# A change to a kernel

A Trainium2 kernel in raw Bass. Each change is traced through the code before it is run; then its result is given, and at the end why.

## The inputs

From the reference program:

~~~python
kernel_name = 'mk_dlrm_tower_d1_rec_r8_2fca9b'
~~~

The reference program's inputs, by name, type and shape:

~~~text
dense_ctx: float32 [512, 16]
ids: int32 [512, 32]
tbl_0: float32 [12500, 256]
tbl_1: float32 [1000, 256]
tbl_2: float32 [1000, 256]
tbl_3: float32 [1250, 256]
tbl_4: float32 [12500, 256]
tbl_5: float32 [12500, 256]
tbl_6: float32 [12500, 256]
tbl_7: float32 [1000, 256]
tbl_8: float32 [12500, 256]
tbl_9: float32 [1000, 256]
tbl_10: float32 [1250, 256]
tbl_11: float32 [1250, 256]
tbl_12: float32 [1000, 256]
tbl_13: float32 [1250, 256]
tbl_14: float32 [1000, 256]
tbl_15: float32 [1000, 256]
tbl_16: float32 [12500, 256]
tbl_17: float32 [1250, 256]
tbl_18: float32 [12500, 256]
tbl_19: float32 [1250, 256]
tbl_20: float32 [12500, 256]
tbl_21: float32 [1250, 256]
tbl_22: float32 [1250, 256]
tbl_23: float32 [1000, 256]
tbl_24: float32 [1000, 256]
tbl_25: float32 [1250, 256]
tbl_26: float32 [1250, 256]
tbl_27: float32 [1250, 256]
tbl_28: float32 [1250, 256]
tbl_29: float32 [1250, 256]
tbl_30: float32 [1000, 256]
tbl_31: float32 [1000, 256]
W_top1: float32 [512, 512]
b_top1: float32 [512]
W_top2: float32 [512, 256]
b_top2: float32 [256]
W_top3: float32 [256, 1]
~~~

## The kernel

This version passes the check below.

~~~python
from contextlib import ExitStack
import concourse.bass as bass
from concourse import mybir
F32 = mybir.dt.float32
I32 = mybir.dt.int32
U8 = mybir.dt.uint8
ALU = mybir.AluOpType
ACT = mybir.ActivationFunctionType
P = 128
FIELDS = 32
QUADS = P // FIELDS
BATCH = 512
DIM = 256
CHUNKS = DIM // P
GROUPS = BATCH // QUADS
SLOTS = FIELDS // QUADS
H1 = 512
H2 = 256
N1 = H1 // P
N2 = H2 // P
DENSE = 16
ROW_BYTES = DIM * 4
BLOCK = 128
BLOCKS = BATCH // BLOCK
BLOCK_GROUPS = BLOCK // QUADS
HOTS = (0, 4, 4, 2)
HOT = max(HOTS)
HOT_CHUNKS = 8
HOT_BATCH = BATCH - BLOCK
UNIT = tuple((l, b) for b in range(BLOCKS - 1) for l in range(HOT - HOTS[b + 1], HOT))
UNITS = len(UNIT)
UNIT_STEPS = HOT_CHUNKS * CHUNKS
MASKS = 3
COLD = tuple(FIELDS - hot for hot in HOTS)
OWN = tuple(QUADS * cold for cold in COLD)
BLOCK_FETCHES = tuple(BLOCK_GROUPS - hot for hot in HOTS)
FIRST_FETCH = tuple(sum(BLOCK_FETCHES[:b]) for b in range(BLOCKS))
FETCHES = sum(BLOCK_FETCHES)
PAIRS = FETCHES // 2
RING = 24
PARTS = tuple((BLOCK_GROUPS * b + first, BLOCK_GROUPS * b + end) for b in range(BLOCKS)
              for first, end in (((0, 16), (16, 32)) if b < BLOCKS - 1 else
                                 ((0, 8), (8, 16), (16, 24), (24, 32))))
SET = 32
SETS = BLOCK // SET
FIRST_SET = len(PARTS) - SETS
HALF = FIELDS // 2
FOURS = HALF // QUADS
PACKED = FOURS + 1
ALONE = ((3, 15, 0), (2, 11, 60))
MOVED = ((1, 7, 20, 0), (0, 3, 24, 1))
DENSE_ALONE = 104
MOVES = len(ALONE) + len(MOVED)
SINGLE = (43, 83, 109)
SP_ROWS = 320
ACT_ROWS = P * len(SINGLE) - SP_ROWS
ACT_ROW_PAIRS = range(10, 42)
LOAD = 32
GATHERED = tuple(n for n in range(FETCHES) if n not in SINGLE)
FIRST_IDLE_PASSES = (26, 36)
SET_AT = {52: 0, 55: 1}
SUM_AT = {56: 0, 57: 1}
def block_of(fetch):
    return max(b for b in range(BLOCKS) if fetch >= FIRST_FETCH[b])
def group_of(fetch):
    b = block_of(fetch)
    return BLOCK_GROUPS * b + fetch - FIRST_FETCH[b]
def groups_by(pair):
    fetch = 2 * pair + 2
    return group_of(fetch) if fetch < FETCHES else GROUPS
def last_pair(b):
    return (FIRST_FETCH[b] + BLOCK_FETCHES[b]) // 2 - 1
def dots_by_pair():
    at = {}
    for part, (_, end) in enumerate(PARTS[:-1]):
        ready = next(pair for pair in range(PAIRS) if groups_by(pair) >= end)
        if part >= FIRST_SET:
            first, pieces = ready + 1, ((0, 4), (4, 8))
        elif end == BLOCK_GROUPS * (BLOCKS - 1):
            first, pieces = ready + 2, ((0, 4), (4, 8))
        else:
            first, pieces = ready + 2, ((0, 2), (2, 4), (4, 6), (6, 8))
        for i, piece in enumerate(pieces):
            at.setdefault(first + i, []).append((part, piece))
    return at
DOTS_AT = dots_by_pair()
MOVE_AT = {**{21 + n: ((0, n),) for n in range(MOVES)}, **{35 + n: ((1, n),) for n in range(MOVES)},
           47: ((2, 0), (2, 1)), 48: ((2, 2), (2, 3))}
def mlp_stages():
    at = {}
    for n in range(2 * N1):
        at.setdefault(26 + n, []).append(("h1", 0, n // 2, n % 2, 2))
    for m in range(N2):
        at.setdefault(35 + m, []).append(("h2", 0, m))
    at.setdefault(38, []).append(("y", 0))
    for n in range(N1):
        at.setdefault(40 + n, []).append(("h1", 1, n // 2, n % 2, 2))
    for m in range(2, N1):
        at.setdefault(42 + m, []).append(("h1", 1, m, 0, 1))
    for m in range(N2):
        at.setdefault(47, []).append(("h2", 1, m))
    at.setdefault(49, []).append(("y", 1))
    for m in range(N1):
        at.setdefault(49 + m, []).append(("h1", 2, m, 0, 1))
    for m in range(N2):
        at.setdefault(54, []).append(("h2", 2, m))
    at.setdefault(55, []).append(("y", 2))
    return at
MLP_AT = mlp_stages()
def lookups_by_pair():
    at = {}
    pair = 1
    for unit in range(UNITS):
        first = 0
        for steps in (5, 5, 6) if unit in (0, 1, 2, 7) else (3, 3, 3, 3, 4) if unit > 7 else (4, 4, 4, 4):
            at[pair] = (unit, first, first + steps)
            first += steps
            pair += 1
    return at
LOOKUP_AT = lookups_by_pair()
UNIT_END = {unit: pair for pair, (unit, _, end) in LOOKUP_AT.items() if end == UNIT_STEPS}
FIRST_USE = {l: min(n for n, (table, _) in enumerate(UNIT) if table == l) for l, _ in UNIT}
UNIT_START = {unit: pair for pair, (unit, first, _) in LOOKUP_AT.items() if first == 0}
LOAD_AT = {1: ("table", 1, 0), 2: ("table", 1, 1), 4: ("table", 2, 0), 5: ("table", 2, 1), 6: ("ids", 1),
           7: ("table", 3, 0), 8: ("table", 3, 1), 9: ("ids", 2),
           **{10 + n: ("w1_packed", n) for n in range(PACKED)}, 16: ("w2",),
           **{24 + n: ("w1", n) for n in range(SLOTS)}}
def tower_kernel(nc, ids, single_ids, hot_ids, hot_tables, tables, dense, w1, w1_packed, w2, vectors, y):
    with ExitStack() as ctx:
        def sb(name, shape, dt=F32):
            return ctx.enter_context(nc.sbuf_tensor(name, shape, dt))
        def psum(name, shape):
            return ctx.enter_context(nc.psum_tensor(name, shape, F32))
        def sem(name):
            return ctx.enter_context(nc.semaphore(name))
        ids_sb = sb("ids_sb", [P, 2, FETCHES], I32)
        idx = sb("idx", [P, FETCHES], I32)
        ident = sb("ident", [P, P])
        rows = sb("rows", [P, RING, DIM])
        single_sb = sb("single_sb", [1, 2, SP_ROWS + ACT_ROWS], I32)
        row_at = sb("row_at", [1, SP_ROWS + ACT_ROWS], I32)
        single_rows = sb("single_rows", [P, len(SINGLE), DIM])
        hot_ids_sb = sb("hot_ids_sb", [P, BLOCKS - 1, HOT, BLOCK], I32)
        hot_number_i = sb("hot_number_i", [P, HOT_CHUNKS], I32)
        hot_number = sb("hot_number", [P, HOT_CHUNKS])
        hot_sb = sb("hot_sb", [P, HOT, HOT_CHUNKS, DIM])
        mask = sb("mask", [P, MASKS, HOT_CHUNKS, BLOCK])
        hot_xt = sb("hot_xt", [P, CHUNKS, HOT_BATCH, HOT])
        xt = sb("xt", [P, 2, CHUNKS, 2, QUADS, FIELDS])
        last_xt = sb("last_xt", [P, BLOCKS - 1, CHUNKS, HOT, QUADS, FIELDS])
        z = sb("z", [P, SLOTS, BATCH])
        z_alone = sb("z_alone", [P, BATCH - BLOCK])
        w1_sb = sb("w1_sb", [P, SLOTS, H1])
        w1_packed_sb = sb("w1_packed_sb", [P, PACKED, H1])
        w2_sb = sb("w2_sb", [P, N1, H2])
        vec_sb = sb("vec_sb", [P, N1 + 2 * N2])
        h1 = sb("h1", [P, N1, BLOCK])
        sums = sb("sums", [P, SETS, H1])
        adder = sb("adder", [P, SET])
        h2 = sb("h2", [P, N2, BLOCK])
        y_row = sb("y_row", [1, BATCH])
        single_u8 = single_rows[:].bitcast(U8)
        tables_u8 = tables.rearrange("r d -> (r d)").bitcast(U8)
        b1 = vec_sb[:, 0:N1]
        b2 = vec_sb[:, N1:N1 + N2]
        w3 = vec_sb[:, N1 + N2:N1 + 2 * N2]
        xt_ps = psum("xt_ps", [P, 2, CHUNKS, 2, P])
        gram_ps = psum("gram_ps", [P, 3, 16, FIELDS])
        hot_ps = psum("hot_ps", [P, 4, BLOCK])
        act_ps = psum("act_ps", [P, 4, BLOCK])
        dve_ps = psum("dve_ps", [P, 4, BLOCK])
        h1_ps = [act_ps[:, 0, :], dve_ps[:, 0, :], act_ps[:, 1, :], dve_ps[:, 1, :]]
        h2_ps = [act_ps[:, 2, :], dve_ps[:, 2, :]]
        y_ps = dve_ps[0:1, 3, :]
        hot_bank = hot_ps[:].rearrange("p a b -> p (a b)")
        last_ps = [xt_ps[:, PAIRS % 2, 0, 0, :], hot_ps[:, 0, :]]
        last_shared_ps = [xt_ps[:, PAIRS % 2, 0:1, 0:1, OWN[-1]:P], hot_ps[:, 0:1, OWN[-1]:P].unsqueeze(1)]
        last_banks = [gram_ps[:, n].rearrange("p a b -> p (a b)")[:, 0:H1 // 2]
                      for n in ((len(PARTS) - 2) % 3, (len(PARTS) - 3) % 3)]
        ids_loaded = sem("ids_loaded")
        single_loaded = sem("single_loaded")
        hot_ids_loaded = [sem(f"hot_ids_loaded_{n}") for n in range(BLOCKS - 1)]
        hot_loaded = [[sem(f"hot_loaded_{l}_{n}") for n in range(2)] for l in range(HOT)]
        dense_loaded = sem("dense_loaded")
        w1_loaded = sem("w1_loaded")
        w1_packed_loaded = sem("w1_packed_loaded")
        z_zeroed = sem("z_zeroed")
        dense_alone_loaded = sem("dense_alone_loaded")
        moved = [sem(f"moved_{b}") for b in range(BLOCKS - 1)]
        w2_loaded = sem("w2_loaded")
        vec_loaded = sem("vec_loaded")
        idx_ready = sem("idx_ready")
        row_summed = sem("row_summed")
        row_at_ready = sem("row_at_ready")
        ident_zeroed = sem("ident_zeroed")
        ident_ready = sem("ident_ready")
        numbered = sem("numbered")
        number_ready = sem("number_ready")
        mask_ready = sem("mask_ready")
        looked_up = sem("looked_up")
        hot_copied = sem("hot_copied")
        rows_landed = [sem(f"rows_landed_{n}") for n in range(RING)]
        single_landed = [sem(f"single_landed_{n}") for n in range(len(SINGLE))]
        transposed = sem("transposed")
        xt_ready = sem("xt_ready")
        xt_last_dve = sem("xt_last_dve")
        xt_last_act = sem("xt_last_act")
        hot_placed = sem("hot_placed")
        hot_placed_last = sem("hot_placed_last")
        gram_done = sem("gram_done")
        adder_ready = sem("adder_ready")
        set_done = sem("set_done")
        set_copied = sem("set_copied")
        last_set_done = sem("last_set_done")
        last_set_act = sem("last_set_act")
        last_set_dve = sem("last_set_dve")
        z_dve = sem("z_dve")
        z_act = sem("z_act")
        h1_done = sem("h1_done")
        h1_act = sem("h1_act")
        h1_dve = sem("h1_dve")
        h2_done = sem("h2_done")
        h2_act = sem("h2_act")
        h2_dve = sem("h2_dve")
        y_done = sem("y_done")
        y_copied = sem("y_copied")
        y_stored = sem("y_stored")
        z_by_quad = z[:].rearrange("p s (g q) -> p q g s", q=QUADS)
        def copy_dots(copy, quads, part, piece):
            first, end = PARTS[part]
            for q, jq in [(q, jq) for q in quads for jq in range(QUADS)][piece[0]:piece[1]]:
                if first < BLOCK_GROUPS * (BLOCKS - 1):
                    last = copy(
                        z_by_quad[FIELDS * jq:FIELDS * (jq + 1), q, first:end, :].rearrange(
                            "p g (h s) -> p g h s", s=FOURS),
                        gram_ps[FIELDS * q:FIELDS * (q + 1), part % 3, 0:end - first, :].rearrange(
                            "p g (h j s) -> p j g h s", j=QUADS, s=FOURS)[:, jq])
                    continue
                lo = 1 if jq == 0 else 0
                last = copy(
                    z_by_quad[FIELDS * jq:FIELDS * (jq + 1), q, first:end, lo:SLOTS],
                    gram_ps[FIELDS * q:FIELDS * (q + 1), part % 3, 0:end - first, SLOTS * jq + lo:SLOTS * (jq + 1)])
            return last
        def copy_own(copy, pair, places):
            bank = pair % 2
            if block_of(2 * pair) == 0:
                return copy(xt[:, bank, :, places].rearrange("p k l q f -> p (k l q f)"),
                            xt_ps[:, bank, :, places].rearrange("p k l r -> p (k l r)"))
            b = block_of(2 * pair)
            return copy(xt[:, bank, :, places].rearrange("p k l q f -> p (k l) q f")[:, :, :, 0:COLD[b]],
                        xt_ps[:, bank, :, places, 0:OWN[b]].rearrange("p k l (q f) -> p (k l) q f", q=QUADS))
        def copy_shared(copy, fetch, ps, chunks, count):
            b = block_of(fetch)
            field = fetch - FIRST_FETCH[b]
            to = last_xt[:, b - 1, chunks, 0:HOTS[b]].rearrange("p k g q f -> p k (g q) f")
            return copy(to[:, :, :, field:field + count].rearrange("p k s f -> p k f s"), ps)
        def place_hot(copy, pair):
            s = QUADS * group_of(2 * pair) - BLOCK
            b = block_of(2 * pair)
            return copy(xt[:, pair % 2].rearrange("p k l q f -> p k (l q) f")[:, :, :, COLD[b]:FIELDS],
                        hot_xt[:, :, s:s + 2 * QUADS, HOT - HOTS[b]:HOT])
        def place_hot_last(copy, b):
            s = BLOCK * b - QUADS * HOTS[b]
            return copy(last_xt[:, b - 1, :, 0:HOTS[b]].rearrange("p k g q f -> p k (g q) f")[:, :, :, COLD[b]:FIELDS],
                        hot_xt[:, :, s:s + QUADS * HOTS[b], HOT - HOTS[b]:HOT])
        def fetch_rows(engine, kind, lo, hi):
            _, starts = nc.values_load_multi_w_load_instructions(
                row_at[:, lo:hi], engines=[kind], min_val=0, max_val=(tables.shape[0] - 1) * ROW_BYTES,
                skip_runtime_bounds_check_because="each DMA checks its own address against the table's end")
            for n, start in enumerate(starts):
                at, p = divmod(lo + n, P)
                yield engine.dma_start(single_u8[p:p + 1, at, :], tables_u8[bass.ds(start, ROW_BYTES)]
                                       ).then_inc(single_landed[at], 16)
        block = ctx.enter_context(nc.Block())
        @block.sync
        def _(sp):
            sp.dma_start(ids_sb[:], ids).then_inc(ids_loaded, 16)
            sp.dma_start(single_sb[:], single_ids).then_inc(single_loaded, 16)
            sp.wait_ge(row_at_ready, 1)
            for lo in range(0, SP_ROWS, LOAD):
                for _ in fetch_rows(sp, mybir.EngineType.SP, lo, min(lo + LOAD, SP_ROWS)):
                    pass
            sp.wait_ge(y_copied, BLOCKS)
            sp.dma_start(y.rearrange("b o -> o b"), y_row[:]).then_inc(y_stored, 16)
            sp.wait_ge(y_stored, 16)
        @block.gpsimd
        def _(pool):
            nc.gpsimd.iota(hot_number_i[:], pattern=[[1, HOT_CHUNKS]], base=0,
                           channel_multiplier=HOT_CHUNKS).then_inc(numbered, 1)
            nc.gpsimd.memset(ident[:], 0.0).then_inc(ident_zeroed, 1)
            pool.wait_ge(ident_zeroed, 1)
            nc.gpsimd.affine_select(out=ident[:], in_=ident[:], compare_op=ALU.not_equal, fill=1.0,
                                    base=0, pattern=[[-1, P]], channel_multiplier=1).then_inc(ident_ready, 1)
            pool.wait_ge(idx_ready, 1)
            for n, fetch in enumerate(GATHERED):
                if n == RING:
                    pool.wait_ge(idx_ready, 2)
                if n >= RING:
                    pool.wait_ge(transposed, GATHERED[n - RING] + 1)
                pool.indirect_dma_start(rows[:, n % RING, :], None, tables,
                                        bass.IndirectOffsetOnAxis(idx[:, fetch:fetch + 1], 0)
                                        ).then_inc(rows_landed[n % RING], 16)
        @block.tensor
        def _(pe):
            def fetched(fetch):
                if fetch in SINGLE:
                    n = SINGLE.index(fetch)
                    pe.wait_ge(single_landed[n], 16 * P)
                    return single_rows[:, n, :]
                n = GATHERED.index(fetch)
                pe.wait_ge(rows_landed[n % RING], 16 * (n // RING + 1))
                return rows[:, n % RING, :]
            def transpose_fetch(fetch):
                x = fetched(fetch)
                for k in range(CHUNKS):
                    last = nc.tensor.transpose(xt_ps[:, fetch // 2 % 2, k, fetch % 2, :], x[:, P * k:P * (k + 1)],
                                               ident[:])
                last.then_inc(transposed, 1)
            def gram_group(g, group_xt):
                part = max(n for n in range(len(PARTS)) if g >= PARTS[n][0])
                at = g - PARTS[part][0]
                if at == 0 and part >= 3:
                    pe.wait_ge(z_dve, part - 2)
                    pe.wait_ge(z_act, part - 2)
                for k in range(CHUNKS):
                    for q in range(QUADS):
                        x = group_xt[:, k, q, :]
                        last = nc.tensor.matmul(gram_ps[FIELDS * q:FIELDS * (q + 1), part % 3, at, :],
                                                x, x, start=(k == 0), stop=(k == CHUNKS - 1))
                last.then_inc(gram_done, 1)
            def gram_fetch(fetch):
                gram_group(group_of(fetch), xt[:, fetch // 2 % 2, :, fetch % 2])
            def gram_last(b):
                pe.wait_ge(hot_placed_last, b)
                for n in range(HOTS[b]):
                    gram_group(BLOCK_GROUPS * (b + 1) - HOTS[b] + n, last_xt[:, b - 1, :, n])
            def wait_placed(pair):
                if block_of(2 * pair) > 0:
                    pe.wait_ge(hot_placed, pair - last_pair(0))
            def gram_pair(pair):
                pe.wait_ge(xt_ready, pair + 1)
                wait_placed(pair)
                for place in range(2):
                    gram_fetch(2 * pair + place)
                b = block_of(2 * pair)
                if b and pair == last_pair(b):
                    gram_last(b)
            def look_up(unit, first, end):
                l, b = UNIT[unit]
                for step in range(first, end):
                    k, c = divmod(step, HOT_CHUNKS)
                    if step == 0:
                        pe.wait_ge(mask_ready, unit + 1)
                        if unit:
                            pe.wait_ge(hot_copied, unit)
                    if unit == FIRST_USE[l] and k == 0 and c % (HOT_CHUNKS // 2) == 0:
                        pe.wait_ge(hot_loaded[l][2 * c // HOT_CHUNKS], 16)
                    last = nc.tensor.matmul(hot_ps[:, k, :], hot_sb[:, l, c, P * k:P * (k + 1)],
                                            mask[:, unit % MASKS, c, :],
                                            start=(c == 0), stop=(c == HOT_CHUNKS - 1))
                if end == UNIT_STEPS:
                    last.then_inc(looked_up, 1)
            def idle(passes):
                for _ in range(passes):
                    nc.tensor.transpose(hot_ps[:, 0, :], ident[:], ident[:])
            def h1_part(b, m, n, count):
                if n == 0:
                    if m == 0 and b:
                        pe.wait_ge(h2_act, b)
                    elif m == 1 and b:
                        pe.wait_ge(y_copied, b)
                    elif m >= 2:
                        pe.wait_ge(h1_dve if m % 2 else h1_act, 2 * b + 1)
                if n == 0 and m == 0:
                    parts = sum(end <= BLOCK_GROUPS * (b + 1) for _, end in PARTS)
                    pe.wait_ge(z_dve, parts)
                    pe.wait_ge(z_act, parts)
                    if b == 0:
                        pe.wait_ge(dense_alone_loaded, 16)
                        pe.wait_ge(w1_packed_loaded, 16 * PACKED)
                    pe.wait_ge(moved[b], 16 * MOVES)
                middle = PACKED - PACKED // count
                for s in range(middle * n, PACKED if n == count - 1 else middle):
                    samples = slice(BLOCK * b, BLOCK * (b + 1))
                    last = nc.tensor.matmul(h1_ps[m], w1_packed_sb[:, s, P * m:P * (m + 1)],
                                            z[:, FOURS + s, samples] if s < FOURS else z_alone[:, samples],
                                            start=(s == 0), stop=(s == PACKED - 1))
                if n == count - 1:
                    last.then_inc(h1_done, 1)
            def multiply_set(n, ps, features):
                if n == 0:
                    pe.wait_ge(dense_loaded, 16)
                    pe.wait_ge(w1_loaded, 16 * SLOTS)
                pe.wait_ge(z_dve, FIRST_SET + n + 1)
                pe.wait_ge(z_act, FIRST_SET + n + 1)
                first = BLOCK * (BLOCKS - 1) + SET * n
                for s in range(SLOTS):
                    q = s % QUADS
                    last = nc.tensor.matmul(ps[SET * q:SET * (q + 1), :], z[:, s, first:first + SET],
                                            w1_sb[:, s, features], start=(s < QUADS), stop=(s >= QUADS))
                return last
            def first_sets(n):
                if n:
                    pe.wait_ge(set_copied, n)
                multiply_set(n, hot_bank, slice(0, H1)).then_inc(set_done, 1)
            def add_set(n, m):
                return nc.tensor.matmul(h1_ps[m][:, SET * n:SET * (n + 1)], sums[:, n, P * m:P * (m + 1)], adder[:])
            def add_first_set(n):
                pe.wait_ge(h2_act, BLOCKS - 1)
                pe.wait_ge(y_copied, BLOCKS - 1)
                pe.wait_ge(adder_ready, 1)
                pe.wait_ge(set_copied, n + 1)
                for m in range(N1):
                    add_set(n, m)
            def h2_part(b, m):
                if b == 0:
                    pe.wait_ge(w2_loaded, 16)
                pe.wait_ge(h1_act, 2 * b + 2)
                for k in (0, 2, 1, 3):
                    if m == 0 and k % 2:
                        pe.wait_ge(h1_dve, 2 * b + k // 2 + 1)
                    last = nc.tensor.matmul(h2_ps[m], w2_sb[:, k, P * m:P * (m + 1)],
                                            h1[:, k, :], start=(k == 0), stop=(k == N1 - 1))
                last.then_inc(h2_done, 1)
            def y_all(b):
                if b == 0:
                    pe.wait_ge(vec_loaded, 16)
                pe.wait_ge(h2_dve, b + 1)
                for m in reversed(range(N2)):
                    if m == 0:
                        pe.wait_ge(h2_act, b + 1)
                    last = nc.tensor.matmul(y_ps, w3[:, m:m + 1], h2[:, m, :],
                                            start=(m == N2 - 1), stop=(m == 0))
                last.then_inc(y_done, 1)
            def mlp_at(pair):
                for kind, *what in MLP_AT.get(pair, ()):
                    if kind == "h1":
                        h1_part(*what)
                    elif kind == "h2":
                        h2_part(*what)
                    else:
                        y_all(*what)
            pe.wait_ge(ident_ready, 1)
            idle(FIRST_IDLE_PASSES[0])
            for place in range(2):
                transpose_fetch(place)
            idle(FIRST_IDLE_PASSES[1])
            for pair in range(1, PAIRS - 1):
                for place in range(2):
                    transpose_fetch(2 * pair + place)
                gram_pair(pair - 1)
                if pair in LOOKUP_AT:
                    look_up(*LOOKUP_AT[pair])
                mlp_at(pair)
                if pair in SET_AT:
                    first_sets(SET_AT[pair])
                if pair in SUM_AT:
                    add_first_set(SUM_AT[pair])
            gram_pair(PAIRS - 2)
            transpose_fetch(FETCHES - 2)
            x = fetched(FETCHES - 1)
            for k in range(CHUNKS):
                last = nc.tensor.transpose(last_ps[k], x[:, P * k:P * (k + 1)], ident[:])
            last.then_inc(transposed, 1)
            pe.wait_ge(xt_ready, PAIRS)
            wait_placed(PAIRS - 1)
            gram_fetch(FETCHES - 2)
            pe.wait_ge(xt_last_dve, 1)
            pe.wait_ge(xt_last_act, 1)
            gram_fetch(FETCHES - 1)
            gram_last(BLOCKS - 1)
            first_sets(SETS - 2)
            for n, ps in enumerate(last_banks):
                multiply_set(SETS - 1, ps, slice(H1 // 2 * n, H1 // 2 * (n + 1))).then_inc(last_set_done, 1)
            add_first_set(SETS - 2)
            pe.wait_ge(last_set_dve, 1)
            add_set(SETS - 1, 0)
            pe.wait_ge(last_set_act, 1)
            add_set(SETS - 1, 2).then_inc(h1_done, 2)
            add_set(SETS - 1, 1)
            add_set(SETS - 1, 3).then_inc(h1_done, 2)
            b = BLOCKS - 1
            for m in range(N2):
                h2_part(b, m)
            y_all(b)
        def last_own(copy, k):
            return copy(xt[:, (PAIRS - 1) % 2, k, 1, :, 0:COLD[-1]],
                        last_ps[k][:, 0:OWN[-1]].rearrange("p (q f) -> p q f", q=QUADS))
        def last_shared(copy, k):
            return copy_shared(copy, FETCHES - 1, last_shared_ps[k], slice(k, k + 1), 1)
        @block.vector
        def _(dve):
            dve.wait_ge(ids_loaded, 16)
            for lo, hi in ((0, RING + 1), (RING + 1, FETCHES)):
                nc.vector.tensor_tensor(idx[:, lo:hi], ids_sb[:, 0, lo:hi], ids_sb[:, 1, lo:hi],
                                        ALU.add).then_inc(idx_ready, 1)
            dve.wait_ge(single_loaded, 16)
            nc.vector.tensor_tensor(row_at[:], single_sb[:, 0, :], single_sb[:, 1, :],
                                    ALU.add).then_inc(row_summed, 1)
            dve.wait_ge(row_summed, 1)
            nc.vector.tensor_scalar(row_at[:], row_at[:], ROW_BYTES, None, ALU.mult).then_inc(row_at_ready, 1)
            nc.vector.memset(z_alone[:], 0.0).then_inc(z_zeroed, 1)
            dve.wait_ge(numbered, 1)
            nc.vector.tensor_copy(hot_number[:], hot_number_i[:]).then_inc(number_ready, 1)
            def make_mask(unit):
                l, b = UNIT[unit]
                if unit == 0:
                    dve.wait_ge(number_ready, 1)
                if unit == 0 or b != UNIT[unit - 1][1]:
                    dve.wait_ge(hot_ids_loaded[b], 16)
                if unit >= MASKS:
                    dve.wait_ge(looked_up, unit - MASKS + 1)
                for c in range(HOT_CHUNKS):
                    last = nc.vector.tensor_scalar(mask[:, unit % MASKS, c, :],
                                                   hot_ids_sb[:, b, l, :],
                                                   hot_number[:, c:c + 1], None, ALU.is_equal)
                last.then_inc(mask_ready, 1)
            def copy_pair(pair):
                dve.wait_ge(transposed, 2 * pair + 2)
                if block_of(2 * pair):
                    copy_shared(nc.vector.tensor_copy, 2 * pair, xt_ps[:, pair % 2, :, :, OWN[block_of(2 * pair)]:P],
                                slice(0, CHUNKS), 2)
                copy_own(nc.vector.tensor_copy, pair, slice(0, 2)).then_inc(xt_ready, 1)
            def dots(part, piece):
                dve.wait_ge(gram_done, PARTS[part][1])
                last = copy_dots(nc.vector.tensor_copy, (0, 1), part, piece)
                if piece[1] == 8:
                    last.then_inc(z_dve, 1)
            def h1_relu(b, m):
                dve.wait_ge(h1_done, N1 * b + m + 1)
                nc.vector.tensor_scalar(h1[:, m, :], h1_ps[m], b1[:, m:m + 1], 0.0,
                                        ALU.add, ALU.max).then_inc(h1_dve, 1)
            def h2_relu(b):
                dve.wait_ge(h2_done, N2 * b + 2)
                nc.vector.tensor_scalar(h2[:, 1, :], h2_ps[1], b2[:, 1:2], 0.0,
                                        ALU.add, ALU.max).then_inc(h2_dve, 1)
            def y_copy(b):
                dve.wait_ge(y_done, b + 1)
                nc.vector.tensor_copy(y_row[:, BLOCK * b:BLOCK * (b + 1)], y_ps).then_inc(y_copied, 1)
            def mlp_behind(pair):
                for kind, b, *what in MLP_AT.get(pair - 1, ()):
                    if kind == "h1" and what[0] % 2 and what[1] == what[2] - 1:
                        h1_relu(b, what[0])
                    elif kind == "h2" and what[0] == 1:
                        h2_relu(b)
                    elif kind == "y":
                        y_copy(b)
            for pair in range(PAIRS - 1):
                if pair == 2:
                    dve.wait_ge(vec_loaded, 16)
                mlp_behind(pair)
                copy_pair(pair)
                if pair == 0:
                    make_mask(0)
                    make_mask(1)
                for unit in range(2, UNITS):
                    if pair == UNIT_START[unit] - 2:
                        make_mask(unit)
                for part, piece in DOTS_AT.get(pair, ()):
                    dots(part, piece)
                if pair == UNIT_END[UNITS - 1]:
                    dve.wait_ge(ident_ready, 1)
                    for q in range(QUADS):
                        here = slice(SET * q, SET * (q + 1))
                        last = nc.vector.tensor_copy(adder[here, :], ident[here, here])
                    last.then_inc(adder_ready, 1)
            part = len(PARTS) - 1
            dve.wait_ge(transposed, FETCHES - 1)
            copy_shared(nc.vector.tensor_copy, FETCHES - 2, xt_ps[:, (PAIRS - 1) % 2, :, 0:1, OWN[-1]:P],
                        slice(0, CHUNKS), 1)
            copy_own(nc.vector.tensor_copy, PAIRS - 1, slice(0, 1)).then_inc(xt_ready, 1)
            dve.wait_ge(transposed, FETCHES)
            last_own(nc.vector.tensor_copy, 0)
            last_shared(nc.vector.tensor_copy, 0).then_inc(xt_last_dve, 1)
            dots(part, (0, 8))
            dve.wait_ge(last_set_done, 1)
            nc.vector.tensor_copy(sums[:, SETS - 1, 0:H1 // 2], last_banks[0]).then_inc(last_set_dve, 1)
            b = BLOCKS - 1
            dve.wait_ge(h1_done, N1 * BLOCKS)
            h1_relu(b, 1)
            h1_relu(b, 3)
            h2_relu(b)
            y_copy(b)
        @block.scalar
        def _(act):
            hot_by_row = hot_tables.rearrange("l (p c) d -> l p c d", c=HOT_CHUNKS)
            def load_table(l, n):
                half = slice(n * HOT_CHUNKS // 2, (n + 1) * HOT_CHUNKS // 2)
                act.dma_start(hot_sb[:, l, half, :], hot_by_row[l, :, half, :]).then_inc(hot_loaded[l][n], 16)
            def load_ids(b):
                act.dma_start(hot_ids_sb[:, b].rearrange("p l n -> p (l n)"),
                              hot_ids[b:b + 1, :].to_broadcast([P, HOT * BLOCK])
                              ).then_inc(hot_ids_loaded[b], 16)
            act.wait_ge(ids_loaded, 16)
            load_ids(0)
            act.wait_ge(rows_landed[0], 16)
            load_table(UNIT[0][0], 0)
            load_table(UNIT[0][0], 1)
            act.dma_start(vec_sb[:], vectors).then_inc(vec_loaded, 16)
            act.wait_ge(z_zeroed, 1)
            act.dma_start(z_alone[DENSE_ALONE:DENSE_ALONE + DENSE, :], dense[0:DENSE, 0:BATCH - BLOCK]).then_inc(dense_alone_loaded, 16)
            act.dma_start(z[0:FIELDS, 0, BATCH - BLOCK:BATCH], dense[:, BATCH - BLOCK:BATCH]
                          ).then_inc(dense_loaded, 16)
            def move_dots(b, n):
                if n == 0:
                    parts = sum(end <= BLOCK_GROUPS * (b + 1) for _, end in PARTS)
                    act.wait_ge(z_dve, parts)
                    act.wait_ge(z_act, parts)
                samples = slice(BLOCK * b, BLOCK * (b + 1))
                if n < len(ALONE):
                    quad, count, first = ALONE[n]
                    to = z_alone[first:first + count * FOURS, samples]
                else:
                    quad, count, first, to_quad = MOVED[n - len(ALONE)]
                    first += FIELDS * to_quad
                    to = z[first:first + count, FOURS:SLOTS, samples]
                act.dma_start(to, z[FIELDS * quad:FIELDS * quad + count, 0:FOURS, samples]).then_inc(moved[b], 16)
            def load_at(pair):
                if pair in LOAD_AT:
                    kind, *what = LOAD_AT[pair]
                    act.wait_ge(transposed, 2 * pair)
                    if kind == "table":
                        load_table(*what)
                    elif kind == "ids":
                        load_ids(*what)
                    elif kind == "w1_packed":
                        act.dma_start(w1_packed_sb[:, what[0], :], w1_packed[:, what[0], :]
                                      ).then_inc(w1_packed_loaded, 16)
                    elif kind == "w1":
                        act.dma_start(w1_sb[:, what[0], :], w1[:, what[0], :]).then_inc(w1_loaded, 16)
                    else:
                        act.dma_start(w2_sb[:], w2.rearrange("(k p) n -> p k n", p=P)).then_inc(w2_loaded, 16)
            def all_rows():
                for lo in range(SP_ROWS, SP_ROWS + ACT_ROWS, LOAD):
                    yield from fetch_rows(act, mybir.EngineType.Activation, lo,
                                          min(lo + LOAD, SP_ROWS + ACT_ROWS))
            rows_left = all_rows()
            def some_rows(pair):
                if pair in ACT_ROW_PAIRS:
                    if pair == ACT_ROW_PAIRS[0]:
                        act.wait_ge(row_at_ready, 1)
                    for _ in range(ACT_ROWS // len(ACT_ROW_PAIRS)):
                        next(rows_left)
            def copy_looked_up(unit):
                l, b = UNIT[unit]
                act.wait_ge(looked_up, unit + 1)
                nc.scalar.copy(hot_xt[:, :, BLOCK * b:BLOCK * (b + 1), l], hot_ps[:, 0:CHUNKS, :]
                               ).then_inc(hot_copied, 1)
            def copy_set(n):
                act.wait_ge(set_done, n + 1)
                nc.scalar.copy(sums[:, n, :], hot_bank).then_inc(set_copied, 1)
            def place(pair):
                if block_of(2 * pair):
                    act.wait_ge(hot_copied, sum(HOTS[:block_of(2 * pair) + 1]))
                    act.wait_ge(gram_done, groups_by(pair - 2))
                    place_hot(nc.scalar.copy, pair).then_inc(hot_placed, 1)
                    b = block_of(2 * pair)
                    if 2 * pair == FIRST_FETCH[b]:
                        place_hot_last(nc.scalar.copy, b).then_inc(hot_placed_last, 1)
            def dots(part, piece):
                act.wait_ge(gram_done, PARTS[part][1])
                last = copy_dots(nc.scalar.copy, (2, 3), part, piece)
                if piece[1] == 8:
                    last.then_inc(z_act, 1)
            def h1_relu(b, m, wait=True):
                if wait:
                    act.wait_ge(h1_done, N1 * b + m + 1)
                nc.scalar.activation(h1[:, m, :], h1_ps[m], ACT.Relu, bias=b1[:, m:m + 1]).then_inc(h1_act, 1)
            def h2_relu(b):
                act.wait_ge(h2_done, N2 * b + 1)
                nc.scalar.activation(h2[:, 0, :], h2_ps[0], ACT.Relu, bias=b2[:, 0:1]).then_inc(h2_act, 1)
            def mlp_behind(pair):
                for kind, b, *what in MLP_AT.get(pair - 1, ()):
                    if kind == "h1" and what[0] % 2 == 0 and what[1] == what[2] - 1:
                        h1_relu(b, what[0])
                    elif kind == "h2" and what[0] == 0:
                        h2_relu(b)
            for pair in range(PAIRS - 1):
                mlp_behind(pair)
                load_at(pair)
                for b, n in MOVE_AT.get(pair, ()):
                    move_dots(b, n)
                for unit in range(UNITS):
                    if UNIT_END[unit] == pair - 1:
                        copy_looked_up(unit)
                place(pair + 1)
                if pair == 2:
                    act.wait_ge(vec_loaded, 16)
                for part, piece in DOTS_AT.get(pair, ()):
                    dots(part, piece)
                if pair - 1 in SET_AT:
                    copy_set(SET_AT[pair - 1])
                some_rows(pair)
            part = len(PARTS) - 1
            act.wait_ge(transposed, FETCHES)
            last_own(nc.scalar.copy, 1)
            last_shared(nc.scalar.copy, 1).then_inc(xt_last_act, 1)
            dots(part, (0, 8))
            copy_set(SETS - 2)
            act.wait_ge(last_set_done, 2)
            nc.scalar.copy(sums[:, SETS - 1, H1 // 2:H1], last_banks[1]).then_inc(last_set_act, 1)
            b = BLOCKS - 1
            act.wait_ge(h1_done, N1 * b + N1 // 2)
            h1_relu(b, 0, False)
            h1_relu(b, 2, False)
            h2_relu(b)
def interaction_weights(w_top1, order):
    import numpy as np
    out = np.zeros((QUADS, FIELDS, SLOTS, w_top1.shape[1]), w_top1.dtype)
    number = np.zeros((FIELDS, FIELDS), np.int64)
    i, j = np.triu_indices(FIELDS, k=1)
    number[i, j] = number[j, i] = np.arange(len(i))
    out[j // SLOTS, i, j % SLOTS] = w_top1[number[order[i], order[j]]]
    out[0, :DENSE, 0] = w_top1[len(i):]
    return out.reshape(P, SLOTS, -1)
def packed_weights(w_top1, order):
    import numpy as np
    out = np.zeros((P, PACKED, w_top1.shape[1]), w_top1.dtype)
    number = np.zeros((FIELDS, FIELDS), np.int64)
    i, j = np.triu_indices(FIELDS, k=1)
    number[i, j] = number[j, i] = np.arange(len(i))
    alone = {quad: first for quad, _, first in ALONE}
    free = {quad: FIELDS * to + first for quad, _, first, to in MOVED}
    for a, b in zip(i, j):
        h, quad, s = b // HALF, b % HALF // FOURS, b % FOURS
        if h:
            at = (FIELDS * quad + a, s)
        elif quad in free:
            at = (free[quad] + a, s)
        else:
            at = (alone[quad] + FOURS * a + s, FOURS)
        out[at] = w_top1[number[order[a], order[b]]]
    out[DENSE_ALONE:DENSE_ALONE + DENSE, FOURS] = w_top1[len(i):]
    return out
def kernel(**inputs):
    import numpy as np
    import concourse.bacc as bacc
    from concourse.bass_utils import run_bass_kernel_spmd
    a = {name: np.asarray(x) for name, x in inputs.items()}
    tables = [a[f"tbl_{f}"] for f in range(FIELDS)]
    starts = np.cumsum([0] + [len(t) for t in tables[:-1]]).astype(np.int32)
    by_size = sorted(range(FIELDS), key=lambda f: len(tables[f]))
    order = np.array(sorted(by_size[HOT:]) + by_size[:HOT])
    sample = np.zeros((P, FETCHES), np.int64)
    field = np.zeros((P, FETCHES), np.int64)
    for fetch in range(FETCHES):
        b = block_of(fetch)
        width, own = COLD[b], OWN[b]
        sample[:own, fetch] = QUADS * group_of(fetch) + np.arange(own) // width
        field[:own, fetch] = order[np.arange(own) % width]
        sample[own:, fetch] = BLOCK * (b + 1) - (P - own) + np.arange(P - own)
        field[own:, fetch] = order[fetch - FIRST_FETCH[b]] if b else 0
    ids = np.stack([a["ids"][sample, field], starts[field]], axis=1)
    dense = np.zeros((FIELDS, BATCH), a["dense_ctx"].dtype)
    dense[:DENSE] = a["dense_ctx"].T
    arrays = {
        "ids": np.ascontiguousarray(ids),
        "single_ids": np.ascontiguousarray(ids[:, :, list(SINGLE)].transpose(1, 2, 0).reshape(1, 2, -1)),
        "hot_ids": np.ascontiguousarray(
            a["ids"][BLOCK:, order[FIELDS - HOT:]].reshape(BLOCKS - 1, BLOCK, HOT).transpose(0, 2, 1).reshape(BLOCKS - 1, -1)),
        "hot_tables": np.stack([np.concatenate([tables[f], np.zeros((P * HOT_CHUNKS - len(tables[f]), DIM),
                                                                    tables[f].dtype)]) for f in order[FIELDS - HOT:]]),
        "tables": np.concatenate(tables, axis=0),
        "dense": dense,
        "w1": interaction_weights(a["W_top1"], order),
        "w1_packed": packed_weights(a["W_top1"], order),
        "w2": np.ascontiguousarray(a["W_top2"]),
        "vectors": np.ascontiguousarray(np.concatenate(
            [a[n].reshape(-1, P) for n in ("b_top1", "b_top2", "W_top3")], axis=0).T),
    }
    nc = bacc.Bacc("TRN2", target_bir_lowering=False, num_devices=1)
    args = [nc.dram_tensor(name, x.shape, mybir.dt.from_np(x.dtype), kind="ExternalInput").ap()
            for name, x in arrays.items()]
    y = nc.dram_tensor("y", (BATCH, 1), F32, kind="ExternalOutput").ap()
    tower_kernel(nc, *args, y)
    run = run_bass_kernel_spmd(nc, [arrays], core_ids=[0])
    return run.results[0]["y"]
~~~

## The check

Each version is built for the chip and then run in the instruction-level simulator with its race detector on. The run must end, and the outputs must be finite and agree with the reference within bounds. A version can fail by a data race, a semaphore race, a deadlock, NaN or inf, wrong values, a read of memory that it has not written, or a refusal by the build. The simulator fills memory that was never written with NaN and refuses most reads of bytes that still belong to an earlier tile.

## Change 1, to the kernel above

~~~diff
--- before.py
+++ after.py
@@ -23,7 +23,7 @@
 BLOCK = 128
 BLOCKS = BATCH // BLOCK
 BLOCK_GROUPS = BLOCK // QUADS
-HOTS = (0, 4, 4, 2)
+HOTS = (0, 4, 4, 3)
 HOT = max(HOTS)
 HOT_CHUNKS = 8
 HOT_BATCH = BATCH - BLOCK
@@ -36,10 +36,11 @@
 BLOCK_FETCHES = tuple(BLOCK_GROUPS - hot for hot in HOTS)
 FIRST_FETCH = tuple(sum(BLOCK_FETCHES[:b]) for b in range(BLOCKS))
 FETCHES = sum(BLOCK_FETCHES)
-PAIRS = FETCHES // 2
+PAIRS = FETCHES // 2 + 1
 RING = 24
 PARTS = tuple((BLOCK_GROUPS * b + first, BLOCK_GROUPS * b + end) for b in range(BLOCKS)
-              for first, end in (((0, 16), (16, 32)) if b < BLOCKS - 1 else
+              for first, end in (((0, 16), (16, 32)) if b < BLOCKS - 2 else
+                                 ((0, 16), (16, 24), (24, 32)) if b < BLOCKS - 1 else
                                  ((0, 8), (8, 16), (16, 24), (24, 32))))
 SET = 32
 SETS = BLOCK // SET
@@ -59,7 +60,7 @@
 GATHERED = tuple(n for n in range(FETCHES) if n not in SINGLE)
 FIRST_IDLE_PASSES = (26, 36)
 SET_AT = {52: 0, 55: 1}
-SUM_AT = {56: 0, 57: 1}
+SUM_AT = {56: 0}
 def block_of(fetch):
     return max(b for b in range(BLOCKS) if fetch >= FIRST_FETCH[b])
 def group_of(fetch):
@@ -77,7 +78,7 @@
         if part >= FIRST_SET:
             first, pieces = ready + 1, ((0, 4), (4, 8))
         elif end == BLOCK_GROUPS * (BLOCKS - 1):
-            first, pieces = ready + 2, ((0, 4), (4, 8))
+            first, pieces = ready + 2, ((0, 8),)
         else:
             first, pieces = ready + 2, ((0, 2), (2, 4), (4, 6), (6, 8))
         for i, piece in enumerate(pieces):
@@ -85,7 +86,7 @@
     return at
 DOTS_AT = dots_by_pair()
 MOVE_AT = {**{21 + n: ((0, n),) for n in range(MOVES)}, **{35 + n: ((1, n),) for n in range(MOVES)},
-           47: ((2, 0), (2, 1)), 48: ((2, 2), (2, 3))}
+           46: ((2, 0), (2, 1)), 47: ((2, 2), (2, 3))}
 def mlp_stages():
     at = {}
     for n in range(2 * N1):
@@ -99,12 +100,12 @@
         at.setdefault(42 + m, []).append(("h1", 1, m, 0, 1))
     for m in range(N2):
         at.setdefault(47, []).append(("h2", 1, m))
-    at.setdefault(49, []).append(("y", 1))
+    at.setdefault(48, []).append(("y", 1))
     for m in range(N1):
-        at.setdefault(49 + m, []).append(("h1", 2, m, 0, 1))
+        at.setdefault(48 + m, []).append(("h1", 2, m, 0, 1))
     for m in range(N2):
-        at.setdefault(54, []).append(("h2", 2, m))
-    at.setdefault(55, []).append(("y", 2))
+        at.setdefault(53, []).append(("h2", 2, m))
+    at.setdefault(54, []).append(("y", 2))
     return at
 MLP_AT = mlp_stages()
 def lookups_by_pair():
@@ -112,7 +113,7 @@
     pair = 1
     for unit in range(UNITS):
         first = 0
-        for steps in (5, 5, 6) if unit in (0, 1, 2, 7) else (3, 3, 3, 3, 4) if unit > 7 else (4, 4, 4, 4):
+        for steps in (5, 5, 6) if unit in (0, 1, 2, 7) else (3, 3, 3, 3, 4) if unit > 9 else (4, 4, 4, 4):
             at[pair] = (unit, first, first + steps)
             first += steps
             pair += 1
@@ -173,8 +174,8 @@
         h2_ps = [act_ps[:, 2, :], dve_ps[:, 2, :]]
         y_ps = dve_ps[0:1, 3, :]
         hot_bank = hot_ps[:].rearrange("p a b -> p (a b)")
-        last_ps = [xt_ps[:, PAIRS % 2, 0, 0, :], hot_ps[:, 0, :]]
-        last_shared_ps = [xt_ps[:, PAIRS % 2, 0:1, 0:1, OWN[-1]:P], hot_ps[:, 0:1, OWN[-1]:P].unsqueeze(1)]
+        last_ps = [xt_ps[:, (PAIRS - 1) % 2, 0, 0, :], hot_ps[:, 0, :]]
+        last_shared_ps = [xt_ps[:, (PAIRS - 1) % 2, 0:1, 0:1, OWN[-1]:P], hot_ps[:, 0:1, OWN[-1]:P].unsqueeze(1)]
         last_banks = [gram_ps[:, n].rearrange("p a b -> p (a b)")[:, 0:H1 // 2]
                       for n in ((len(PARTS) - 2) % 3, (len(PARTS) - 3) % 3)]
         ids_loaded = sem("ids_loaded")
@@ -457,14 +458,13 @@
                 if pair in SUM_AT:
                     add_first_set(SUM_AT[pair])
             gram_pair(PAIRS - 2)
-            transpose_fetch(FETCHES - 2)
             x = fetched(FETCHES - 1)
+            pe.wait_ge(set_copied, 2)
             for k in range(CHUNKS):
                 last = nc.tensor.transpose(last_ps[k], x[:, P * k:P * (k + 1)], ident[:])
             last.then_inc(transposed, 1)
-            pe.wait_ge(xt_ready, PAIRS)
+            add_first_set(1)
             wait_placed(PAIRS - 1)
-            gram_fetch(FETCHES - 2)
             pe.wait_ge(xt_last_dve, 1)
             pe.wait_ge(xt_last_act, 1)
             gram_fetch(FETCHES - 1)
@@ -484,7 +484,7 @@
                 h2_part(b, m)
             y_all(b)
         def last_own(copy, k):
-            return copy(xt[:, (PAIRS - 1) % 2, k, 1, :, 0:COLD[-1]],
+            return copy(xt[:, (PAIRS - 1) % 2, k, 0, :, 0:COLD[-1]],
                         last_ps[k][:, 0:OWN[-1]].rearrange("p (q f) -> p q f", q=QUADS))
         def last_shared(copy, k):
             return copy_shared(copy, FETCHES - 1, last_shared_ps[k], slice(k, k + 1), 1)
@@ -565,10 +565,6 @@
                         last = nc.vector.tensor_copy(adder[here, :], ident[here, here])
                     last.then_inc(adder_ready, 1)
             part = len(PARTS) - 1
-            dve.wait_ge(transposed, FETCHES - 1)
-            copy_shared(nc.vector.tensor_copy, FETCHES - 2, xt_ps[:, (PAIRS - 1) % 2, :, 0:1, OWN[-1]:P],
-                        slice(0, CHUNKS), 1)
-            copy_own(nc.vector.tensor_copy, PAIRS - 1, slice(0, 1)).then_inc(xt_ready, 1)
             dve.wait_ge(transposed, FETCHES)
             last_own(nc.vector.tensor_copy, 0)
             last_shared(nc.vector.tensor_copy, 0).then_inc(xt_last_dve, 1)
~~~

### Trace

1. Hunks in order.
- `HOTS` last entry 2→3: alters `COLD`, `OWN`, `UNIT`, `BLOCK_FETCHES`, `FETCHES`, and all shapes built on them.
- `PAIRS = FETCHES // 2 + 1`; `PARTS` gives block 2 three parts instead of two, which shifts the `gram_ps` bank rotation (`part % 3`).
- `SUM_AT` loses 57.
- `dots_by_pair`: the part ending at group 96 gets one piece `(0, 8)`.
- `MOVE_AT` for block 2: pairs 46, 47 instead of 47, 48 (semaphores `z_dve`, `z_act`, `moved[2]`).
- `mlp_stages`: y(1), h1(2), h2(2) and y(2) one pair earlier.
- `lookups_by_pair`: five-way split only for units above 9.
- `last_ps` and `last_shared_ps` use bank `(PAIRS - 1) % 2`.
- PE tail: no transpose or gram of `FETCHES - 2`, a new wait on `set_copied`, `add_first_set(1)` moved there.
- `last_own` writes place 0; the DVE tail drops the copies of fetch `FETCHES - 2` and one `xt_ready` increment.

2. Constants. `BLOCK_FETCHES` = (32, 28, 28, 29), `FIRST_FETCH` = (0, 32, 60, 88), `FETCHES` = 117, `PAIRS` = 59. Pair 58 holds fetch 116 alone, in place 0. `OWN` = (128, 112, 112, 116): each last-block fetch carries 12 shared rows, 3 groups of 4 samples. The 29 fetches give fields 0 to 28, which matches `COLD[3]` = 29. Fields 29 to 31 come from `hot_xt` tables 1 to 3, and `UNIT` for b=2 lists l = 1, 2, 3. The layout closes. `SINGLE` (43, 83, 109) stays below 117.

3. Lookups. `UNITS` = 11. Units 0–2 take pairs 1–9, units 3–6 take 10–25, unit 7 26–28, unit 8 29–32, unit 9 33–36, unit 10 37–41 with 3+3+3+3+4 = 16 steps. `copy_looked_up(10)` runs at ACT pair 42. The first place of block 3 is `place(44)` at ACT pair 43, which waits `hot_copied` ≥ 11. Block 2 begins with `place(30)` at ACT pair 29, waiting for 8; unit 7 ends at 28 and is copied at 29 just before `place`. Closes.

4. Parts. `PARTS` now has 2+2+3+4 = 11 entries, and `FIRST_SET` = 7. Block 2 gives part 4 (64,80), part 5 (80,88), part 6 (88,96). Ready pairs from `groups_by`:
- part 4: pair 37 looks at fetch 76, group 80; pieces at pairs 39, 40, 41, 42.
- part 5: pair 41 looks at fetch 84, group 64+24 = 88. Its end is 88, not 96, and 5 < 7, so it falls to the four-piece branch `((0, 2), (2, 4), (4, 6), (6, 8))` at `ready + 2`: pairs 43, 44, 45, 46.
- part 6: pair 43 looks at fetch 88, group 96; the changed line puts `(0, 8)` at pair 45.
So part 6 finishes at pair 45 and part 5 only at pair 46. The semaphore increments only where `piece[1] == 8`.

5. Question: does the out-of-order finish break a wait? `MOVE_AT` now has `46: ((2, 0), (2, 1))`. On ACT, `move_dots(2, 0)` has n == 0 and computes parts with `end <= 96`, which is 2+2+3 = 7, then issues `act.wait_ge(z_dve, parts)` and `act.wait_ge(z_act, parts)`.
ACT's own increments of `z_act` before that point: parts 0 to 4 (the last at pair 42) and part 6 at pair 45, which is 6. The seventh belongs to part 5, piece (6, 8), at pair 46.

6. Order inside the ACT iteration of pair 46: `mlp_behind(pair)`, `load_at(pair)`, then `for b, n in MOVE_AT.get(pair, ()): move_dots(b, n)`, then the copies of lookups, `place(pair + 1)`, and only then `for part, piece in DOTS_AT.get(pair, ()): dots(part, piece)`. The wait for 7 therefore stands ahead of the only instruction that supplies the seventh increment, on the same stream. `z_act` is incremented nowhere else: `dots` in the scalar block is its one producer.
An ACT stream runs in its own order; the Trainium skill calls the ScalarE queue strict FIFO, and the sequencer's wait precedes the later copies in the program. ACT stays at `z_act` = 6 for ever.

7. Check whether the count could be off by one. Parts 0 and 1: ends 16 and 32; parts 2 and 3: ends 48 and 64. Part 3's ready pair is 29 (fetch 60, group 64), so its pieces are at 31 to 34; all are before 46. Part 7 (96,104): fetch 96 is reached by pair 47, so its pieces are at 48 and 49, after 46. No additional increment arrives by pair 46. In the passing version the part ending at 96 was the fourth piece list, at pairs 45 and 46, and the move stood at 47, so its wait was met. Moving it to 46 while part 5 still ends at 46 removes that margin.

8. Effect on the other engines. ACT never reaches `place(47)`, so `hot_placed` stops short of the 47 − 15 = 32 that `wait_placed(47)` asks for. PE stops there at the latest, `transposed` stops, and DVE and the Pool gathers behind it stop. SP waits for `y_copied` ≥ 4. The run cannot end.

9. Could something fail earlier? Bank reuse before pair 46: part 7 at group 96 waits for z counts of 5, met by parts 0–4, whose part 4 shares its bank (7 % 3 = 1, 4 % 3 = 1). Part 6 reuses bank 0 after part 3, waiting for 4. Part 5 reuses bank 2 after part 2, waiting for 3. Those counts are in part order, so these close. The reordered sixth increment matters only for part 8, after the stall. The earlier lookups use `looked_up` and `hot_copied` unchanged. The DVE masks wait `looked_up` ≥ unit − 2, also met.

10. Operands: `last_ps` with bank 58 % 2 = 0 agrees with `fetch // 2 % 2` = 0 for fetch 116, and `last_own` writes place 0, read by `gram_fetch(116)`. `set_copied` ≥ 2 guards `hot_ps` before the last transposes. `wait_placed(58)` asks 43, and pairs 16 to 58 give 43. These close.

11. One more late fault. `last_pair(3)` = 117 // 2 − 1 = 57, previously 58. `gram_pair(PAIRS - 2)` is pair 57, so its unchanged `if b and pair == last_pair(b): gram_last(b)` now runs `gram_last(3)` before fetch 116 exists. It reads field 28 of `last_xt[:, 2]`, which only `last_shared` writes later. It also adds three early `gram_done` increments, so `dots` of the last part (wait for 128) may start while the second `gram_last` writes the same bank. This lies in the tail, past the stall, and is not reached.

12. Ranking: the self-wait of ACT at pair 46 holds on every schedule and comes before the tail faults of step 11. The forecast is a deadlock: ACT waits for `z_act` ≥ 7 ahead of its own seventh increment.

Verdict before the run: it deadlocks (chance of passing: 2 in 100).

### Result

The version deadlocked.

~~~text
DeadlockException: Deadlock detected!
simulate(): machine quiescent with 52 timeline(s) still parked — deadlock:
  core 0 I-1026: parked on SemWait { wait: SyncWait { sync_type: semaphore, id: 182, ant_name: Some("y_copied"), wait_mode: sem_ge_imm, wait_value: Some(4), wait_reg: None }, receive_overhead_ns: 0 }
  core 0 I-3027: parked on SemWait { wait: SyncWait { sync_type: semaphore, id: 164, ant_name: Some("hot_placed"), wait_mode: sem_ge_imm, wait_value: Some(32), wait_reg: None }, receive_overhead_ns: 29 }
  core 0 I-3840: parked on SemWait { wait: SyncWait { sync_type: semaphore, id: 166, ant_name: Some("gram_done"), wait_mode: sem_ge_imm, wait_value: Some(104), wait_reg: None }, receive_overhead_ns: 7 }
[cut]
~~~

## Trying a fix

Steps 5 and 6 found it: ACT waits for `z_act` 7 before part 5's last piece at pair 46, so `hot_placed` stays below the 32 of `I-3027`. Part 5 must finish before part 6. Step 11's early `gram_last(3)` is mended in `last_pair` too.

~~~diff
--- before.py
+++ after.py
@@ -71,5 +71,5 @@
     return group_of(fetch) if fetch < FETCHES else GROUPS
 def last_pair(b):
-    return (FIRST_FETCH[b] + BLOCK_FETCHES[b]) // 2 - 1
+    return (FIRST_FETCH[b] + BLOCK_FETCHES[b] + 1) // 2 - 1
 def dots_by_pair():
     at = {}
@@ -78,5 +78,5 @@
         if part >= FIRST_SET:
             first, pieces = ready + 1, ((0, 4), (4, 8))
-        elif end == BLOCK_GROUPS * (BLOCKS - 1):
+        elif end > BLOCK_GROUPS * (BLOCKS - 1) - BLOCK_GROUPS // 2:
             first, pieces = ready + 2, ((0, 8),)
         else:
~~~

Part 5 is copied whole at pair 43, after part 4 at 42 and before part 6 at 45, so both z counts reach 7 before the moves at 46 and rise in part order. `last_pair` stays 15, 29 and 43, and becomes 58 for block 3, which leaves `gram_last(3)` to the tail and `gram_done` at 128. The untried tail is the main risk, though its banks, counts and waits close on paper. Chance of passing: 88 in 100.

The patched version passed the check.

The pass confirms that the run now ends with right values and no reported race; the patched version was not run on a chip. Moving part 5 to pair 43 cures the wait and keeps the moves at 46 and 47. It gives up spreading part 5's copies over four pairs. The try's sentence "Part 5 must finish before part 6" is stricter than the fault asks: part 5's last piece has only to stand ahead of ACT's wait for 7. `MOVE_AT` back at 47 and 48 would meet that too (not run), although part 6 would still raise the z counts before part 5. No run tested the `last_pair` hunk alone.

## Why change 1 failed

A wait can be met only by increments that do not stand behind it in its own engine's program. The Trainium skill on debugging hangs lists unsatisfiable semaphore waits as a cause, so by the code a chip would hang too (not run). Before the change the part ending at 96 also finished at pair 46, but its move stood at pair 47. The second fault's rule: the last groups of a block may run only after its last fetch.

The trace in hindsight. The forecast was right; steps 4 to 6 decided it.

Step 7 has one false phrase: "the part ending at 96 was the fourth piece list". It took the second branch, `((0, 4), (4, 8))`; pairs 45 and 46 are correct.

The printed waits of the message agree with step 8 for PE and SP. ACT's own wait for `z_act` is not among the printed lines; it follows from the code. Step 8 gives DVE the wrong semaphore: `transposed` at 98 meets `copy_pair(48)`, and DVE parks in `dots` of part 7 at pair 48, the printed wait for `gram_done` 104. Step 8 is false about the Pool: PE transposes fetches 96 and 97 before it parks, so `transposed` reaches 98, and the last gather waits only for `GATHERED[89] + 1` = 92, so the Pool gathers do not stop.

Step 11's tail fault recounts correctly, but no run reached it: the stall came first, and the patched version computes (117 + 1) // 2 - 1 = 58, a pair never given to `gram_pair`. Step 9 is wrong that the reordered sixth increment matters for part 8: `h1_part(2, 0, 0, 1)` makes PE wait for z counts of 7 at pair 48, and group 104, the first of part 8, comes only at pair 49, so part 5 would have been copied by then.

To carry over. When a schedule table moves a semaphore wait earlier or splits the parts it counts, list the pair at which every counted increment is issued, and check that every increment the wait needs from its own engine stands ahead of it in that engine's program, within the loop body too.
